# A change to a kernel

A Trainium2 kernel in raw Bass. Each change is traced through the code before it is run; then its result is given, and at the end why.

## The reference

~~~python
import numpy as np
import jax
import jax.numpy as jnp
def _softmax(x, axis=-1):
    return jax.nn.softmax(x, axis=axis)
def _gelu(x):
    return jax.nn.gelu(x, approximate=True)
def _silu(x):
    return jax.nn.silu(x)
def _sigmoid(x):
    return jax.nn.sigmoid(x)
def _layernorm(x, axis=-1, eps=1e-5):
    m = jnp.mean(x, axis=axis, keepdims=True)
    v = jnp.var(x, axis=axis, keepdims=True)
    return (x - m) / jnp.sqrt(v + eps)
def _scatter_add(tgt, idx, src, axis=0):
    return tgt.at[idx].add(src)
def _segment_sum(src, seg, n):
    return jax.ops.segment_sum(src, seg, n)
kernel_name = 'mk_rec_standalone_d1_rec_5a872a'
def setup_inputs(seed: int = 0):
    np.random.seed(seed)
    _w = jnp.asarray
    def _rec_inputs():
        import jax
        import jax.numpy as jnp
        _rk = jax.random.key(seed)
        r_inputs = -7.10856e-05 + 0.999911 * jax.random.normal(jax.random.fold_in(_rk, 1), (16384, 4096), jnp.float32)
        return r_inputs
    r_inputs = _rec_inputs()
    def _L0_rec_setup():
        import jax, jax.numpy as jnp
        import numpy as np
        B, D, L = (16384, 4096, 6)
        key = jax.random.key(seed)
        k_x, k_w = jax.random.split(key)
        inputs = jax.random.normal(k_x, (B, D), dtype=jnp.float32)
        bound = float(np.sqrt(6.0 / (D + 1)))
        w = jax.random.uniform(k_w, (L, D, 1), dtype=jnp.float32, minval=-bound, maxval=bound)
        b = jnp.zeros((L, D), dtype=jnp.float32)
        return {'inputs': inputs, 'w': w, 'b': b}
    _L0_rec_all = _L0_rec_setup()
    _L0_rec_in = {k: v for k, v in _L0_rec_all.items() if k in ('w', 'b', )}
    del _L0_rec_all
    return {
        "r_inputs": r_inputs,
        "L0_rec_w": _L0_rec_in["w"],
        "L0_rec_b": _L0_rec_in["b"],
    }
def reference(r_inputs, L0_rec_w, L0_rec_b):
    import jax
    import jax.numpy as jnp
    def _L0_rec_ref(inputs, w, b):
        import jax, jax.numpy as jnp
        import numpy as np
        B, D, L = (16384, 4096, 6)
        x0 = inputs
        def step(x, wb):
            wi, bi = wb
            xw = jnp.matmul(x, wi)
            x_new = x0 * xw + bi + x
            return (x_new, None)
        x, _ = jax.lax.scan(step, inputs, (w, b))
        return x
    y = _L0_rec_ref(r_inputs, L0_rec_w, L0_rec_b)
    return y
_drawn_inputs = setup_inputs
def setup_inputs(seed=0):
    import zlib
    import numpy as np
    out = dict(_drawn_inputs(seed))
    spreads = {'L0_rec_b': (0.0, 0.1)}
    factors = {}
    for name, (base, spread) in spreads.items():
        noise = np.random.default_rng([zlib.crc32(name.encode()), seed]).standard_normal(out[name].shape)
        drawn = base * np.exp(spread * noise) if base else spread * noise
        out[name] = jnp.asarray(drawn.astype(out[name].dtype))
    for name, factor in factors.items():
        out[name] = (out[name] * factor).astype(out[name].dtype)
    return out
~~~

## The kernel

This version passes the check below.

~~~python
from contextlib import ExitStack
import concourse.bass as bass
from concourse import mybir
F32 = mybir.dt.float32
ALU = mybir.AluOpType
ACT = mybir.ActivationFunctionType
P = 128
Q = 32
G = P // Q
TB = 2
BR = 4
KM = 2
NCHUNK = 4
LP = 8
BANK = 512
HALF_BANKS = 4
def cross_network(nc, x, w, b, out):
    rows, D = x.shape
    L = w.shape[0]
    n_tiles = rows // P
    n_batches = n_tiles // TB
    n_slots = BR * TB
    n_rounds = n_batches // BR
    CH = D // NCHUNK
    KB = CH // Q
    HALF = HALF_BANKS * BANK
    n_halves = D // HALF
    assert L <= LP and G * LP == Q and n_tiles % n_slots == 0 and D % HALF == 0 and CH % (Q * G) == 0
    w_rows = w.rearrange("l d a -> l (d a)")
    with ExitStack() as ctx:
        def sb(name, shape):
            return ctx.enter_context(nc.sbuf_tensor(name, shape, F32))
        def ps(name, shape):
            return ctx.enter_context(nc.psum_tensor(name, shape, F32))
        def sem(name):
            return ctx.enter_context(nc.semaphore(name))
        tiles = sb("tiles", [P, n_slots, D])
        blocks = sb("blocks", [P, NCHUNK, TB, CH])
        weights = sb("weights", [P, D // Q, Q])
        c_last = sb("c_last", [P, D])
        ones = sb("ones", [P, P])
        earlier = sb("earlier", [L, LP])
        ident = sb("ident", [L, LP])
        group_mask = sb("group_mask", [P, G])
        lanes = sb("lanes", [P, P // LP])
        layer_sel = sb("layer_sel", [P, KM, LP])
        cw_part = sb("cw_part", [L, n_halves])
        cw_sum = sb("cw_sum", [L, 1])
        cw_diag = sb("cw_diag", [L, LP])
        cw = sb("cw", [P, LP])
        spread = sb("spread", [P, TB, KM, G, Q])
        growth = sb("growth", [P, TB, LP])
        scale = sb("scale", [P, 2, TB, LP])
        w_stage = tiles[:, n_slots - 1, :]
        b_stage = tiles[0:L, n_slots - 2, :]
        cw_prod = tiles[0:L, n_slots - 3, :]
        dots = ps("dots", [P, TB, KM, Q])
        turned = ps("turned", [P, TB, LP])
        scratch = ps("scratch", [P, HALF])
        x_landed = [sem(f"x_landed{s}") for s in range(n_slots)]
        y_stored = [sem(f"y_stored{s}") for s in range(n_slots)]
        w_landed = [sem(f"w_landed{g}") for g in range(G)]
        b_landed = sem("b_landed")
        stage_zeroed = sem("stage_zeroed")
        ones_ready = sem("ones_ready")
        zeros_ready = sem("zeros_ready")
        masks_built = sem("masks_built")
        weights_ready = sem("weights_ready")
        group_mask_ready = sem("group_mask_ready")
        scratch_filled = sem("scratch_filled")
        products_summed = sem("products_summed")
        cw_summed = sem("cw_summed")
        cw_diag_ready = sem("cw_diag_ready")
        scratch_copied = sem("scratch_copied")
        blocks_ready = sem("blocks_ready")
        blocks_used = sem("blocks_used")
        dots_spread = sem("dots_spread")
        turned_ready = sem("turned_ready")
        growth_ready = sem("growth_ready")
        scale_ready = sem("scale_ready")
        tiles_done = sem("tiles_done")
        block = ctx.enter_context(nc.Block())
        @block.sync
        def _(sp):
            sp.dma_start(b_stage, b).then_inc(b_landed, 16)
            sp.dma_start(tiles[:, 0, :], x[0:P, :]).then_inc(x_landed[0], 16)
            sp.wait_ge(stage_zeroed, 2)
            for g in range(G):
                at = g * Q + g * LP
                sp.dma_start(w_stage[at:at + L, :], w_rows).then_inc(w_landed[g], 16)
            for s in range(1, n_slots):
                if s == n_slots - 3:
                    sp.wait_ge(products_summed, n_halves)
                    sp.wait_ge(weights_ready, 1)
                sp.dma_start(tiles[:, s, :], x[s * P:(s + 1) * P, :]).then_inc(x_landed[s], 16)
            with sp.Fori(1, n_rounds) as r:
                for s in range(n_slots):
                    sp.wait_ge(y_stored[s], r * 16)
                    sp.dma_start(tiles[:, s, :], x[bass.ds((r * n_slots + s) * P, P), :]).then_inc(x_landed[s], 16)
        @block.gpsimd
        def _(pool):
            nc.gpsimd.memset(w_stage[:, 0:D // 2], 0.0).then_inc(stage_zeroed, 1)
            nc.gpsimd.memset(layer_sel[:], 0.0).then_inc(zeros_ready, 1)
            nc.gpsimd.memset(ident[:], 0.0).then_inc(zeros_ready, 1)
            pool.wait_ge(ones_ready, 1)
            nc.gpsimd.affine_select(out=earlier[:], in_=ones[0:L, 0:LP], compare_op=ALU.is_ge, fill=0.0,
                                    base=-1, pattern=[[1, LP]], channel_multiplier=-1).then_inc(masks_built, 1)
            pool.wait_ge(zeros_ready, 2)
            nc.gpsimd.affine_select(out=ident[:], in_=ident[:], compare_op=ALU.not_equal, fill=1.0,
                                    base=0, pattern=[[-1, LP]], channel_multiplier=1).then_inc(masks_built, 1)
            for q in range(P // LP):
                m = q // G % KM
                nc.gpsimd.affine_select(out=layer_sel[:, m, :], in_=layer_sel[:, m, :],
                                        compare_op=ALU.not_equal, fill=1.0,
                                        base=-q * LP, pattern=[[-1, LP]],
                                        channel_multiplier=1).then_inc(masks_built, 1)
                pool.wait_ge(masks_built, 3 + q)
            nc.gpsimd.affine_select(out=lanes[:], in_=ones[:, 0:P // LP], compare_op=ALU.is_ge, fill=0.0,
                                    base=0, pattern=[[-LP, P // LP]],
                                    channel_multiplier=1).then_inc(masks_built, 1)
            pool.wait_ge(masks_built, 3 + P // LP)
            nc.gpsimd.affine_select(out=lanes[:], in_=lanes[:], compare_op=ALU.is_ge, fill=0.0,
                                    base=LP - 1, pattern=[[LP, P // LP]],
                                    channel_multiplier=-1).then_inc(masks_built, 1)
        @block.scalar
        def _(act):
            for h in range(n_halves):
                act.wait_ge(scratch_filled, h + 1)
                nc.scalar.copy(c_last[:, h * HALF:(h + 1) * HALF], scratch[:]).then_inc(scratch_copied, 1)
            act.wait_ge(scratch_filled, 2 * n_halves + 1)
            nc.scalar.copy(cw[:], scratch[:, 0:LP]).then_inc(scratch_copied, 1)
            def make_growth(batch, first=False):
                act.wait_ge(blocks_used, (batch + 1) * NCHUNK)
                if first:
                    act.wait_ge(group_mask_ready, 1)
                for g in range(G):
                    nc.scalar.activation(spread[:, :, :, g, :], dots[:], ACT.Copy,
                                         scale=group_mask[:, g:g + 1]).then_inc(dots_spread, 1)
                act.wait_ge(turned_ready, batch + 1)
                if not first:
                    act.wait_ge(scale_ready, batch * TB)
                nc.scalar.activation(growth[:], turned[:], ACT.Identity,
                                     bias=ones[:, 0:1]).then_inc(growth_ready, 1)
            def store(batch, round_, q):
                for t in range(TB):
                    s = q * TB + t
                    act.wait_ge(tiles_done, batch * TB + t + 1)
                    act.dma_start(out[bass.ds((round_ * n_slots + s) * P, P), :],
                                  tiles[:, s, :]).then_inc(y_stored[s], 16)
            make_growth(0, first=True)
            for q in range(1, BR):
                store(q - 1, 0, q - 1)
                make_growth(q)
            with act.Fori(1, n_rounds) as r:
                store(r * BR - 1, r - 1, BR - 1)
                make_growth(r * BR)
                for q in range(1, BR):
                    store(r * BR + q - 1, r, q - 1)
                    make_growth(r * BR + q)
            store(n_batches - 1, n_rounds - 1, BR - 1)
            for s in range(n_slots):
                act.wait_ge(y_stored[s], 16 * n_rounds)
        @block.vector
        def _(dve):
            nc.vector.memset(w_stage[:, D // 2:D], 0.0).then_inc(stage_zeroed, 1)
            nc.vector.memset(ones[:], 1.0).then_inc(ones_ready, 1)
            for g in range(G):
                dve.wait_ge(w_landed[g], 16)
            dve.wait_ge(stage_zeroed, 2)
            nc.vector.transpose(weights[:].rearrange("p k q -> p (k q)"), w_stage).then_inc(weights_ready, 1)
            for t in range(TB):
                dve.wait_ge(x_landed[t], 16)
                for c in range(NCHUNK):
                    last = nc.vector.transpose(blocks[:, c, t, :], tiles[:, t, c * CH:(c + 1) * CH])
                    if t == TB - 1:
                        last.then_inc(blocks_ready, 1)
            for h in range(n_halves):
                dve.wait_ge(scratch_filled, n_halves + h + 1)
                at = slice(h * HALF, (h + 1) * HALF)
                nc.vector.tensor_tensor_reduce(out=cw_prod[:, at], in0=scratch[0:L, :], in1=w_stage[0:L, at],
                                               scale=1.0, scalar=0.0, op0=ALU.mult, op1=ALU.add,
                                               accum_out=cw_part[:, h:h + 1]).then_inc(products_summed, 1)
            dve.wait_ge(products_summed, n_halves)
            nc.vector.reduce_sum(cw_sum[:], cw_part[:], mybir.AxisListType.X).then_inc(cw_summed, 1)
            dve.wait_ge(cw_summed, 1)
            dve.wait_ge(masks_built, 4 + P // LP)
            nc.vector.tensor_scalar(cw_diag[:], ident[:], cw_sum[:, 0:1], None, ALU.mult).then_inc(cw_diag_ready, 1)
            nc.vector.reduce_sum(group_mask[:], lanes[:].rearrange("p (i g) -> p g i", g=G),
                                 mybir.AxisListType.X).then_inc(group_mask_ready, 1)
            def transpose_chunk(batch, q, c):
                nc.vector.transpose(blocks[:, c, :, :].rearrange("p t n -> p (t n)"),
                                    tiles[:, q * TB:(q + 1) * TB, c * CH:(c + 1) * CH]
                                    ).then_inc(blocks_ready, 1)
            def scan(batch, q):
                dve.wait_ge(growth_ready, batch + 1)
                for t in range(TB):
                    nc.vector.tensor_tensor_scan(scale[:, q % 2, t, 0:L], growth[:, t, 0:L], cw[:, 0:L],
                                                 1.0, ALU.mult, ALU.add).then_inc(scale_ready, 1)
            def finish(batch, q, t):
                s = q * TB + t
                dve.wait_ge(scale_ready, batch * TB + t + 1)
                nc.vector.scalar_tensor_tensor(out=tiles[:, s, :], in0=tiles[:, s, :],
                                               scalar=scale[:, q % 2, t, L - 1:L], in1=c_last[:],
                                               op0=ALU.mult, op1=ALU.add).then_inc(tiles_done, 1)
            def transpose_and_finish(batch, q, landed):
                for s in range(q * TB, (q + 1) * TB):
                    dve.wait_ge(x_landed[s], landed)
                for c in range(NCHUNK):
                    dve.wait_ge(blocks_used, (batch - 1) * NCHUNK + c + 1)
                    transpose_chunk(batch, q, c)
                    if c == 1:
                        scan(batch - 1, (q - 1) % BR)
                    if c % 2 == 1:
                        finish(batch - 1, (q - 1) % BR, c // 2)
            dve.wait_ge(scratch_copied, n_halves + 1)
            for q in range(1, BR):
                transpose_and_finish(q, q, 16)
            with dve.Fori(1, n_rounds) as r:
                for q in range(BR):
                    transpose_and_finish(r * BR + q, q, r * 16 + 16)
            scan(n_batches - 1, BR - 1)
            for t in range(TB):
                finish(n_batches - 1, BR - 1, t)
        @block.tensor
        def _(pe):
            pe.wait_ge(b_landed, 16)
            pe.wait_ge(ones_ready, 1)
            pe.wait_ge(masks_built, 2)
            for h in range(2 * n_halves):
                if 1 <= h <= n_halves:
                    pe.wait_ge(scratch_copied, h)
                if h > n_halves:
                    pe.wait_ge(products_summed, h - n_halves)
                for c in range(HALF_BANKS):
                    at = (h % n_halves) * HALF + c * BANK
                    into = scratch[:, c * BANK:(c + 1) * BANK]
                    if h >= n_halves:
                        last = nc.tensor.matmul(into[0:L, :], earlier[:, 0:L], b_stage[:, at:at + BANK],
                                                start=True, stop=True)
                    else:
                        last = nc.tensor.matmul(into, ones[0:L, :], b_stage[:, at:at + BANK],
                                                start=True, stop=True)
                last.then_inc(scratch_filled, 1)
            pe.wait_ge(cw_diag_ready, 1)
            nc.tensor.matmul(scratch[:, 0:LP], ones[0:L, :], cw_diag[:], start=True,
                             stop=True).then_inc(scratch_filled, 1)
            pe.wait_ge(weights_ready, 1)
            parts = G // KM
            def batch_dots(batch, first=False):
                if not first:
                    pe.wait_ge(dots_spread, batch * G)
                for c in range(NCHUNK):
                    pe.wait_ge(blocks_ready, batch * NCHUNK + c + 1)
                    for k in range(0, KB, KM):
                        i = k // KM % parts
                        at = i * KM * Q
                        last = nc.tensor.matmul(dots[at:at + KM * Q, :, :, :],
                                                weights[:, c * KB + k:c * KB + k + KM, :],
                                                blocks[:, c, :, k * Q:(k + KM) * Q],
                                                start=(c == 0 and k < parts * KM),
                                                stop=(c == NCHUNK - 1 and k >= KB - parts * KM),
                                                tile_position=(0, at))
                    last.then_inc(blocks_used, 1)
                pe.wait_ge(dots_spread, batch * G + G)
                if not first:
                    pe.wait_ge(growth_ready, batch)
                else:
                    pe.wait_ge(masks_built, 4 + P // LP)
                for t in range(TB):
                    for m in range(KM):
                        last = nc.tensor.matmul(turned[:, t, :], spread[:, t, m, :, :], layer_sel[:, m, :],
                                                start=(m == 0), stop=(m == KM - 1))
                last.then_inc(turned_ready, 1)
            batch_dots(0, first=True)
            with pe.Fori(1, n_batches) as n:
                batch_dots(n)
_INS = ["r_inputs", "L0_rec_w", "L0_rec_b"]
def kernel(**inputs):
    import numpy as _np
    import concourse.bacc as _bacc
    from concourse import mybir as _mybir
    from concourse.bass_utils import run_bass_kernel_spmd as _run
    nc = _bacc.Bacc("TRN2", target_bir_lowering=False, num_devices=1)
    arrays, args = {}, []
    for name in _INS:
        a = _np.ascontiguousarray(inputs[name])
        arrays[f"in_{name}_dram"] = a
        args.append(nc.dram_tensor(f"in_{name}_dram", a.shape, _mybir.dt.from_np(a.dtype), kind="ExternalInput").ap())
    shape = tuple(arrays["in_r_inputs_dram"].shape)
    out = nc.dram_tensor("out_0_dram", shape, _mybir.dt.float32, kind="ExternalOutput").ap()
    cross_network(nc, *args, out)
    r = _run(nc, [arrays], core_ids=[0])
    return r.results[0]["out_0_dram"]
~~~

## The check

Each version is built for the chip and then run in the instruction-level simulator with its race detector on. The run must end, and the outputs must be finite and agree with the reference within bounds. A version can fail by a data race, a semaphore race, a deadlock, NaN or inf, wrong values, a read of memory that it has not written, or a refusal by the build. The simulator fills memory that was never written with NaN and refuses most reads of bytes that still belong to an earlier tile.

## Change 1, to the kernel above

~~~diff
--- before.py
+++ after.py
@@ -53,7 +53,6 @@
         scale = sb("scale", [P, 2, TB, LP])
         w_stage = tiles[:, n_slots - 1, :]
         b_stage = tiles[0:L, n_slots - 2, :]
-        cw_prod = tiles[0:L, n_slots - 3, :]
         dots = ps("dots", [P, TB, KM, Q])
         turned = ps("turned", [P, TB, LP])
         scratch = ps("scratch", [P, HALF])
@@ -89,7 +88,7 @@
                 at = g * Q + g * LP
                 sp.dma_start(w_stage[at:at + L, :], w_rows).then_inc(w_landed[g], 16)
             for s in range(1, n_slots):
-                if s == n_slots - 3:
+                if s == n_slots - 2:
                     sp.wait_ge(products_summed, n_halves)
                     sp.wait_ge(weights_ready, 1)
                 sp.dma_start(tiles[:, s, :], x[s * P:(s + 1) * P, :]).then_inc(x_landed[s], 16)
@@ -177,7 +176,7 @@
             for h in range(n_halves):
                 dve.wait_ge(scratch_filled, n_halves + h + 1)
                 at = slice(h * HALF, (h + 1) * HALF)
-                nc.vector.tensor_tensor_reduce(out=cw_prod[:, at], in0=scratch[0:L, :], in1=w_stage[0:L, at],
+                nc.vector.tensor_tensor_reduce(out=w_stage[0:L, at], in0=scratch[0:L, :], in1=w_stage[0:L, at],
                                                scale=1.0, scalar=0.0, op0=ALU.mult, op1=ALU.add,
                                                accum_out=cw_part[:, h:h + 1]).then_inc(products_summed, 1)
             dve.wait_ge(products_summed, n_halves)
@@ -208,19 +207,20 @@
                 for c in range(NCHUNK):
                     dve.wait_ge(blocks_used, (batch - 1) * NCHUNK + c + 1)
                     transpose_chunk(batch, q, c)
-                    if c == 1:
-                        scan(batch - 1, (q - 1) % BR)
-                    if c % 2 == 1:
-                        finish(batch - 1, (q - 1) % BR, c // 2)
+                finish(batch - 1, (q - 1) % BR, TB - 1)
+                scan(batch, q)
+                for t in range(TB - 1):
+                    finish(batch, q, t)
             dve.wait_ge(scratch_copied, n_halves + 1)
+            scan(0, 0)
+            for t in range(TB - 1):
+                finish(0, 0, t)
             for q in range(1, BR):
                 transpose_and_finish(q, q, 16)
             with dve.Fori(1, n_rounds) as r:
                 for q in range(BR):
                     transpose_and_finish(r * BR + q, q, r * 16 + 16)
-            scan(n_batches - 1, BR - 1)
-            for t in range(TB):
-                finish(n_batches - 1, BR - 1, t)
+            finish(n_batches - 1, BR - 1, TB - 1)
         @block.tensor
         def _(pe):
             pe.wait_ge(b_landed, 16)
~~~

### Trace

1. The hunks, in order.
 - `cw_prod` (rows 0..5 of slot 5) is deleted.
 - On the SP queue, the wait on `products_summed` and `weights_ready` moves from s == 5 to s == 6.
 - `tensor_tensor_reduce` now writes its product into `w_stage[0:L, at]` (slot 7), which is also its `in1`.
 - In `transpose_and_finish`, the scan and finishes leave the chunk loop. Four transposes are now followed by `finish(batch - 1, .., 1)`, `scan(batch, q)` and `finish(batch, q, 0)`.
 - A prologue `scan(0, 0)`, `finish(0, 0, 0)` is added, and the tail becomes one `finish(63, 3, 1)`.

 Constants: n_tiles = 128, n_batches = 64, n_slots = 8, n_rounds = 16, CH = 1024, KB = 32, HALF = 2048, n_halves = 2. No space is added.

2. Slot 5. Does anything still stage there? `w_stage` is slot 7 and `b_stage` is slot 6, and no line names `cw_prod` any more. SP may therefore load slot 5 without a wait. The first reader is batch 2 (slots 4, 5), behind `dve.wait_ge(x_landed[s], landed)` with 16. This closes.

3. Slots 6 and 7. Before loading slot 6, SP waits for `products_summed` 2 and `weights_ready` 1.
 - Slot 6 is read by PE matmuls h = 0..3. The second reduce waits for `scratch_filled` 4, which the last matmul of h = 3 raises, so `products_summed` 2 means all reads of `b_stage` are over.
 - Slot 7 is read by the weights transpose (`weights_ready`), and read and written by the two reduces (`products_summed`). The load of s = 7 follows on the same queue after both waits.

 Both slots are covered.

4. In-place reduce. Is `out` equal to `in1` legal and safe? Both are `w_stage[0:L, at]` with the same start, shape and step, so each element is read at the position later written. `in0` is PSUM, so there is only one PSUM input and one SBUF tensor input. fp32 with two tensor sources has no 2-port mode, so the half-split hazard described in the Trainium skill's VectorE page does not apply. The halves are columns 0:2048 and 2048:4096, so h = 1 never reads what h = 0 wrote. The value accumulated into `cw_part` is unchanged.

5. Could the reduce overwrite rows 0..5 before the weights transpose has read them? Both run on VectorE, and the transpose is issued first. DVE has no wait on `weights_ready`, and `scratch_filled` 3 does not depend on the transpose, so only the engine's own order separates them. The PSUM and VectorE pages give that queue as strict FIFO. They also say a following op does not start until the pipe empties, with an exception for ops that are not held, and they warn about a read after a write. This case is a write after a read: the earlier instruction streams its input first, and eight transposes of tiles 0 and 1 lie between. The code also leans on this order where only the t = 1 transposes raise `blocks_ready` while PE reads the t = 0 half too. No failure follows. `w_stage` has no later reader as weights, because PE uses `weights`.

6. Prologue. `dve.wait_ge(scratch_copied, n_halves + 1)` is 3, so `c_last` (two copies) and `cw` (third) are in place. `scan(0, 0)` waits for `growth_ready` 1. Can that be reached?
 - ACT `make_growth(0)` needs `blocks_used` 4 and `group_mask_ready` 1. DVE has already issued the batch 0 transposes (`blocks_ready` 4) and the group mask.
 - PE needs `masks_built` 20 from Pool, `dots_spread` 4 from ACT, and then raises `turned_ready` 1.

 None of these needs a later DVE instruction. The scan raises `scale_ready` to 2, and `finish(0, 0, 0)` waits for 1 and raises `tiles_done` to 1.

7. First trip, batch 1. Transposes wait for `x_landed[2..3]` at 16 and `blocks_used` 1..4, already reached. They raise `blocks_ready` to 8. Then `finish(0, 0, 1)` raises `tiles_done` to 2. `scan(1, 1)` waits for `growth_ready` 2.
 - ACT is in `store(0, 0, 0)`, which needs `tiles_done` 1 and 2, both issued before the scan. Then comes `make_growth(1)`.
 - It needs `blocks_used` 8. PE needs `dots_spread` 4 and `blocks_ready` 8, both met.
 - PE's second phase needs `dots_spread` 8 and `growth_ready` 1. ACT then needs `turned_ready` 2 and `scale_ready` 2, met by the prologue.

 The possible cycle (scan waiting on growth, growth behind a store, the store waiting on a finish) opens because t = 1 of the previous batch is finished before the scan.

8. Middle trip, r = 1, q = 0, batch 4. Transposes need `x_landed[0..1]` at 32. SP loads them after `y_stored` 16, from the store of batch 0. `finish(3, 3, 1)` touches slot 7 with scale parity 1 and raises `tiles_done` to 8. ACT's `store(3, 0, 3)` needs 7 and 8. `scan(4, 0)` waits for `growth_ready` 5, and `make_growth(4)` needs `scale_ready` 8, raised by scan 3. `finish(4, 0, 0)` waits for `scale_ready` 9. The numbers agree.

9. Does the earlier `finish(batch, q, 0)` overwrite x before it is transposed? All four chunks of that batch are issued first, and `growth_ready` for the batch depends on PE having consumed them through `blocks_ready`. So the in-place write comes after every read.

10. Scale parity. `scan(b)` writes q % 2 while `finish(b - 1, 1)`, of the other parity, is issued before it. `scan(b + 2)` waits for `growth_ready` b + 3, behind the stores of batches b and b + 1, hence behind both finishes of b. `growth` is overwritten only after `scale_ready` batch * 2. No stale pair arises.

11. Last trip, batch 63: transposes, `finish(62, 2, 1)`, `scan(63, 3)`, `finish(63, 3, 0)`, then the tail `finish(63, 3, 1)`. That is 64 scans, `scale_ready` 128 and `tiles_done` 128. ACT's last store waits for 127 and 128. Every tile is finished once, in order t = 0, 1 per batch. Each counter has one incrementing engine and thresholds that only grow.

12. Weighing. The change costs overlap, but no trip shows a cycle, a missed tile or a wrong buffer. The riskiest new access is the reduce writing `w_stage[0:L, at]` after the weights transpose. It is closed by VectorE's own in-order queue, and towards SP by `sp.wait_ge(products_summed, n_halves)` with `sp.wait_ge(weights_ready, 1)`. What remains is the chance that a detector wants a semaphore for that same-engine write after read. The forecast is a pass.

Verdict before the run: it passes the check (chance of passing: 87 in 100).

### Result

The version failed with a data race.

~~~text
RaceCondition: Single-core race (core 0)
WRITE(tiles) without proper synchronization with prior op READ(tiles) which is DVE instruction #3, but this WRITE is only synchronized with DVE instructions through #2.
Prior Instruction I-477 : DVE StreamTranspose wait:S[stage_zeroed]>=2 out=[dt.float32@weights_set:[[4096, 128], [1, 4096]]] in=[dt.float32@tiles_set+28672:[[32768, 128], [1, 4096]]]  update:S[weights_ready]++1
Current Instruction I-489 : DVE TENSOR_TENSOR_REDUCE wait:S[scratch_filled]>=3 out=[dt.float32@tiles_set+28672:[[32768, 6], [1, 2048]], dt.float32@cw_part_set:[[2, 6], [1, 1]]] in=[dt.float32@scratch_set:[[2048, 6], [1, 2048]], dt.float32@tiles_set+28672:[[32768, 6], [1, 2048]], 0, 1] isa_opcode=174 verify=True op_name=TENSOR_TENSOR_REDUCE rd1_en=True subdim=0 shape=CustomDveShape.TTSS imm2=0.0 row=1 perf_max=0 stateful=False 
~~~

## Trying a fix

Prior instruction I-477, DVE #3, is the weights transpose reading `w_stage` at `tiles_set+28672`, which is 7 * 4096, slot 7. Current instruction I-489 is the h = 0 reduce, now writing rows 0..5 and 2048 columns there. Its wait, `scratch_filled` 3, reaches DVE only through #2: PE waited on `ones_ready`, while `weights_ready` orders nothing here. The changed `out=w_stage[0:L, at]` set this off; `cw_prod` was separate. Step 5 saw the pair but took queue order for completion. The repair must order both writes after `weights_ready` 1. One wait before the loop does so and keeps the staging saved. The other moved write, `finish(batch, q, 0)`, already follows its transposes through `blocks_ready`, `blocks_used` and `growth_ready`.

~~~diff
--- before.py
+++ after.py
@@ -174,4 +174,5 @@
                     if t == TB - 1:
                         last.then_inc(blocks_ready, 1)
+            dve.wait_ge(weights_ready, 1)
             for h in range(n_halves):
                 dve.wait_ge(scratch_filled, n_halves + h + 1)
~~~

The transpose raises `weights_ready` to 1 before DVE reaches the new wait, so the wait cannot deadlock and both reduces follow the read. No count or allocation changes. The remaining risk is a hidden fault in the moved finishes. `scan(b)` reaches `growth_ready` b + 1 only after the store of batch b - 1, which covers reads of the reused scale half, and the chunk transposes are covered too. A pass is likely. Chance of passing: 93 in 100.

The patched version passed the check.

The run confirms that one wait cures the race and that no second fault was hidden; the patched version was not run on a chip. It keeps the whole change and gives up only DVE running ahead of its own transpose. "The repair must order both writes after `weights_ready` 1" is too strict: a later DVE increment, `blocks_ready`, could serve. "raises `weights_ready` to 1 before DVE reaches the new wait" is not assured; the transpose is only issued before it.

## Why change 1 failed

By the message, the checker credits the reduce with the prior DVE work that its semaphore waits reach, and not with DVE's queue order for this write after a read.

On a chip harm looks unlikely (not run): the Trainium skill's PSUM page calls VectorE's queue strict FIFO, and eight transposes lie between the two. The stale cases measured on its VectorE page are reads after writes, not this direction.

The trace in hindsight. Step 5 met the exact pair and let it go. It wrote that "only the engine's own order separates them" and still concluded "No failure follows". Step 12 repeated the false step, saying that the access "is closed by VectorE's own in-order queue", and kept the detector only as a remaining chance.

The support it offered does not fit. With `if t == TB - 1: last.then_inc(blocks_ready, 1)`, a later increment on DVE is counted for earlier DVE work, and PE does wait on it. That still needs a wait by the consumer, whereas the reduce had none that reached the transpose. Step 5 also misplaces a source: of the two pages it names, only the PSUM page calls the queue strict FIFO.

The printed code held a hint. DVE waits on its own semaphores: `dve.wait_ge(products_summed, n_halves)`, `dve.wait_ge(cw_summed, 1)` and `dve.wait_ge(stage_zeroed, 2)`. The patched version adds one more of that kind.

Step 9 asked the same kind of question and did it properly, by following `blocks_ready` through PE to `growth_ready`. The schedule counts in steps 6 to 11 recount correctly, and the patched version passed with them as they stand. Step 11's "Each counter has one incrementing engine" holds for the schedule's counters but not for `stage_zeroed`, which Pool and DVE both raise; nothing failed by that.

To carry over. When a change in raw Bass redirects a VectorE output onto a buffer that an earlier VectorE instruction reads, trace the writer's semaphore waits back to that reader's own increment, or to that of a later compute instruction on VectorE, or find an explicit drain between the two; under this checker, VectorE's queue order alone does not count as ordering.
